# A change to a kernel

A Trainium2 kernel in Tile for eight cores. Each change is traced through the code before it is run; then its result is given, and at the end why.

## The reference

~~~python
import numpy as np
import jax
import jax.numpy as jnp
def _softmax(x, axis=-1):
    return jax.nn.softmax(x, axis=axis)
def _gelu(x):
    return jax.nn.gelu(x, approximate=True)
def _silu(x):
    return jax.nn.silu(x)
def _sigmoid(x):
    return jax.nn.sigmoid(x)
def _layernorm(x, axis=-1, eps=1e-05):
    m = jnp.mean(x, axis=axis, keepdims=True)
    v = jnp.var(x, axis=axis, keepdims=True)
    return (x - m) / jnp.sqrt(v + eps)
def _scatter_add(tgt, idx, src, axis=0):
    return tgt.at[idx].add(src)
def _segment_sum(src, seg, n):
    return jax.ops.segment_sum(src, seg, n)
kernel_name = 'mk_sandwich_d1_jaxref_r8_1c8e9f'
def setup_float32(seed: int=0):
    np.random.seed(seed)
    _w = jnp.asarray
    def _L0_attn_setup():
        import jax, jax.numpy as jnp
        import numpy as np
        import math
        D_MODEL = 256
        N_HEADS = 16
        D_HEAD = 128
        BATCH = 2
        SEQ = 256
        key = jax.random.key(0)
        ks = jax.random.split(key, 5)
        std = 0.02
        x = jax.random.normal(ks[0], (BATCH, SEQ, D_MODEL), dtype=jnp.float32)
        W_Q = std * jax.random.normal(ks[1], (N_HEADS, D_HEAD, D_MODEL), dtype=jnp.float32)
        W_K = std * jax.random.normal(ks[2], (N_HEADS, D_HEAD, D_MODEL), dtype=jnp.float32)
        W_V = std * jax.random.normal(ks[3], (N_HEADS, D_HEAD, D_MODEL), dtype=jnp.float32)
        W_O = std * jax.random.normal(ks[4], (N_HEADS, D_MODEL, D_HEAD), dtype=jnp.float32)
        return {'x': x, 'W_Q': W_Q, 'W_K': W_K, 'W_V': W_V, 'W_O': W_O}
    _L0_attn_in = _L0_attn_setup()
    def _L0_ffn_setup():
        import jax, jax.numpy as jnp
        import numpy as np
        TOP_K = 8
        key = jax.random.key(0)
        k1, k2, k3 = jax.random.split(key, 3)
        B, S, H, E = (4, 512, 256, 64)
        hidden_states = jax.random.normal(k1, (B, S, H), dtype=jnp.float32)
        router_weight = jax.random.normal(k2, (E, H), dtype=jnp.float32)
        router_bias = jnp.zeros((E,), dtype=jnp.float32)
        expert_bias = jax.random.normal(k3, (E, H), dtype=jnp.float32) * 0.1
        return {'hidden_states': hidden_states, 'router_weight': router_weight, 'router_bias': router_bias, 'expert_bias': expert_bias}
    _L0_ffn_in = _L0_ffn_setup()
    _d = {'L0_attn_x': _L0_attn_in['x'], 'L0_attn_W_Q': _L0_attn_in['W_Q'], 'L0_attn_W_K': _L0_attn_in['W_K'], 'L0_attn_W_V': _L0_attn_in['W_V'], 'L0_attn_W_O': _L0_attn_in['W_O'], 'L0_ffn_router_weight': _L0_ffn_in['router_weight'], 'L0_ffn_router_bias': _L0_ffn_in['router_bias'], 'L0_ffn_expert_bias': _L0_ffn_in['expert_bias']}
    _x0 = _d['L0_attn_x']
    _d['L0_attn_x'] = jax.random.normal(jax.random.fold_in(jax.random.key(0), 1), (4, 256, 256), dtype=_x0.dtype)
    del _x0
    return _d
def reference_float32(L0_attn_x, L0_attn_W_Q, L0_attn_W_K, L0_attn_W_V, L0_attn_W_O, L0_ffn_router_weight, L0_ffn_router_bias, L0_ffn_expert_bias):
    def _L0_attn_ref(x, W_Q, W_K, W_V, W_O):
        import jax, jax.numpy as jnp
        import numpy as np
        import math
        D_MODEL = 256
        N_HEADS = 16
        D_HEAD = 128
        BATCH = 2
        SEQ = 256
        d_head = W_Q.shape[1]
        seq_len = x.shape[1]
        scale = 1.0 / math.sqrt(d_head)
        q = jnp.einsum('bsd,hed->bhse', x, W_Q)
        k = jnp.einsum('bsd,hed->bhse', x, W_K)
        v = jnp.einsum('bsd,hed->bhse', x, W_V)
        scores = jnp.einsum('bhse,bhme->bhsm', q, k) * scale
        causal = jnp.triu(jnp.ones((seq_len, seq_len), dtype=bool), k=1)
        scores = jnp.where(causal, jnp.float32(-1000000000.0), scores)
        pattern = jax.nn.softmax(scores, axis=-1)
        z = jnp.einsum('bhsm,bhme->bhse', pattern, v)
        out = jnp.einsum('bhse,hde->bsd', z, W_O)
        return out
    def _L0_ffn_ref(hidden_states, router_weight, router_bias, expert_bias):
        import jax, jax.numpy as jnp
        import numpy as np
        TOP_K = 8
        B, S, H = hidden_states.shape
        flat = hidden_states.reshape(B * S, H)
        logits = jnp.einsum('th,eh->te', flat, router_weight) + router_bias
        scores = jax.nn.softmax(logits, axis=-1)
        topk_w, topk_idx = jax.lax.top_k(scores, TOP_K)
        gathered_bias = expert_bias[topk_idx]
        out = flat * jnp.sum(topk_w, axis=-1, keepdims=True) + jnp.einsum('tk,tkh->th', topk_w, gathered_bias)
        return out.reshape(B, S, H)
    x = L0_attn_x
    x = x + _layernorm(_L0_attn_ref(_layernorm(x, axis=-1), L0_attn_W_Q, L0_attn_W_K, L0_attn_W_V, L0_attn_W_O), axis=-1)
    x = x + _layernorm(_L0_ffn_ref(_layernorm(x, axis=-1), L0_ffn_router_weight, L0_ffn_router_bias, L0_ffn_expert_bias), axis=-1)
    return x
_drawn_inputs = setup_float32
def setup_float32(seed=0):
    import zlib
    import numpy as np
    out = dict(_drawn_inputs(seed))
    spreads = {'L0_ffn_router_bias': (0.0, 0.1)}
    factors = {}
    for name, (base, spread) in spreads.items():
        noise = np.random.default_rng([zlib.crc32(name.encode()), seed]).standard_normal(out[name].shape)
        drawn = base * np.exp(spread * noise) if base else spread * noise
        out[name] = jnp.asarray(drawn.astype(out[name].dtype))
    for name, factor in factors.items():
        out[name] = (out[name] * factor).astype(out[name].dtype)
    return out
def setup_inputs():
    return {k: jnp.asarray(v).astype(jnp.bfloat16) for k, v in setup_float32(0).items()}
def reference(**inputs):
    out = reference_float32(**{k: v.astype(jnp.float32) for k, v in inputs.items()})
    return jax.tree.map(lambda v: v.astype(jnp.bfloat16), out)
~~~

## The kernel

This version passes the check below.

~~~python
import contextlib
import math
import concourse.bass as bass
from concourse import mybir
from concourse.bass import Dst, RemoteDMATransfer
from concourse.kernels.custom_comms.operand import get_peer_info
from concourse.libnrt import ArmIdentity
from concourse.masks import make_identity
FP32 = mybir.dt.float32
BF16 = mybir.dt.bfloat16
ACT = mybir.ActivationFunctionType
ALU = mybir.AluOpType
AX = mybir.AxisListType
EPS = 1e-5
N_ARMS = 128
def input_shard_spec():
    return {
        "L0_attn_x": ("core_a", None, None),
        "L0_attn_W_Q": (("core_b", "hbm"), None, None),
        "L0_attn_W_K": (("core_b", "hbm"), None, None),
        "L0_attn_W_V": (("core_b", "hbm"), None, None),
        "L0_attn_W_O": (("core_b", "hbm"), None, None),
    }
def peers_of(arm):
    base = arm.logical - arm.logical % 8
    by_logical = {}
    for k in range(N_ARMS):
        a = ArmIdentity(k, n=N_ARMS)
        by_logical[a.logical] = a
    return [get_peer_info(arm.pa, by_logical[base + r].pa) for r in range(8)]
def split_mask(masks, per):
    free = 0xFFFF
    out = [0] * len(masks)
    for i in sorted(range(len(masks)), key=lambda i: bin(masks[i]).count("1")):
        got = 0
        for e in range(16):
            if got < per and (free & masks[i]) >> e & 1:
                out[i] |= 1 << e
                free &= ~(1 << e)
                got += 1
        assert got == per
    return out
ORDER = (
    "bn0.D bn1.D ag0.D ag1.D ln0.A ln1.A rs0.A rs1.A ap0.D ap1.D w.32 Tx0.P.0 Tx1.P.12 Ex00.D "
    "Ex01.D Ex02.D w.4 ka0.P.3 qk2.P.4 bn3.D Ek0.A bn2.D qk3.P.5 Eqk2.A ag3.D ag2.D qa0.P.6 "
    "Eqk3.D qk1.P.0 rs2.A v0.P.1 Eq0.A ap3.D Eqk1.A S3.P.2 ap2.D S0.P.3 S2.P.4 Ev0.A M30.D "
    "open.G Tx2.P.56 M00.D S1.P.0 Tx3.P M31.D X30.A w.1 v1.P.1 Ex10.D X00.A Ex11.D M10.D "
    "X31.A w.2 qk4.P.2 mow.D M20.D X10.A qk5.P.5 R3.D M01.D Ev1.A N30.G Eqk4.D v3.P.6 X01.A "
    "N31.G v2.P.3 M11.D X20.A R0.D maw.D S4.P.1 M21.D X11.A N00.G C3.P.2 Ev2.D qk6.P.0 X21.A "
    "N01.G qk7.P.4 R1.D E3.D Ev3.A N10.G Eqk6.D V3.P.3 Eqk5.A C0.P.2 N11.G R2.D M40.D Z3.A "
    "w.1 S6.P.6 E0.D Eqk7.A S5.P.0 N21.G M41.D C1.P.5 V0.P.3 X40.A N20.D S7.P.2 E1.D cew.G "
    "Z0.A C2.P.4 M60.D X41.A V1.P.1 M50.D O0.P.5 E2.D X60.A M51.D w.1 V2.P.3 cee.G R4.D X50.A "
    "Twr.P.4 Z1.D Z2.A M70.D O1.P M61.D N41.G X51.A O2.P M71.D O3.P X61.A R5.D N40.D N50.G "
    "g00.D X70.A w.2 C4.P.0 R6.D N51.D g01.A N60.G R70.D N61.D X71.A w.3 C5.P.1 N70.D sn0.G "
    "E4.D w.1 C70.P.3 E5.A C6.P.6 R71.D V4.P.2 N71.D E70.A Ewr.A V5.P.5 E6.D Z4.A C71.P.0 "
    "V70.P.1 Z5.A V6.P.3 E71.D O4.P.46 Z70.A Z6.A V71.P.2 O5.P Z71.A O6.P O71.P O70.P g11.D "
    "g10.A mox.D sn1.G w.4 Txo.P.5 Exo.A max.D cex.G w.4 raw.P.6 Eraw.A "
)
def kernel(tc, ins, outs):
    nc = tc.nc
    x, out = ins["L0_attn_x"], outs[0]
    wq, wk, wv, wo = (ins["L0_attn_W_" + n] for n in "QKVO")
    wr, rb, eb = ins["L0_ffn_router_weight"], ins["L0_ffn_router_bias"], ins["L0_ffn_expert_bias"]
    H, T, scale = 4, 4, 1.0 / math.sqrt(128.0)
    E_ = mybir.EngineType
    with (
        tc.sbuf_pool(name="cst", bufs=1) as cst,
        tc.sbuf_pool(name="wrk", bufs=8) as wrk,
        tc.sbuf_pool(name="sml", bufs=8) as sml,
        tc.psum_pool(name="ps", bufs=2) as ps,
        tc.manual_schedule(engines={E_.PE, E_.Activation, E_.DVE, E_.Pool, E_.SP}),
        contextlib.ExitStack() as stack,
    ):
        xr = cst.tile([128, T, 256], BF16, name="xr")
        xf = x.rearrange("b s d -> (b s) d")
        xl = xf.rearrange("(t p) d -> p t d", p=128)
        qT, kT, vT = (cst.tile([128, 2, 512], BF16, name=n) for n in ("qT", "kT", "vT"))
        oT = cst.tile([128, 1, 1024], BF16, name="oT")
        ew = cst.tile([128, 256], BF16, name="ew")
        rb_sb = cst.tile([128, 64], BF16, name="rb_sb")
        xo = cst.tile([128, 256], BF16, name="xo")
        nc.sync.dma_start(out=xr[:, 0], in_=xl[:, 0])
        nc.sync.dma_start(out=xr[:, 1], in_=xl[:, 1])
        nc.scalar.preload_act_table_set("natural_log_exp_and_others")
        nc.sync.dma_start_transpose(out=qT[:], in_=wq.rearrange("h e d -> (h e) d"))
        nc.sync.dma_start_transpose(out=kT[:], in_=wk.rearrange("h e d -> (h e) d"))
        nc.sync.dma_start(out=xr[:, 2:4], in_=xl[:, 2:4])
        nc.sync.dma_start_transpose(out=vT[:], in_=wv.rearrange("h e d -> (h e) d"))
        nc.sync.dma_start_transpose(out=oT[:], in_=wo.rearrange("h d e -> (h d) e"))
        nc.sync.dma_start(out=ew[0:64], in_=eb[:, :])
        nc.sync.dma_start(out=ew[64:128], in_=wr[:, :])
        nc.sync.dma_start(out=rb_sb[:], in_=rb[:].unsqueeze(0).to_broadcast([128, 64]))
        pid = nc.sync.partition_id()
        xv = xf.rearrange("(t q r) d -> q t r d", q=4, r=32)
        nc.sync.dma_start(
            out=xo[:], in_=xv[bass.ds(pid % 4, 1)].rearrange("q t r d -> (q t) r d"))
        epst = cst.tile([128, 1], FP32, name="epst")
        nc.vector.memset(epst[:], EPS)
        ident = cst.tile([128, 128], BF16, name="ident")
        make_identity(nc, ident[:])
        mask = cst.tile([128, 256], FP32, name="mask")
        nc.gpsimd.memset(mask[:], 0.0)
        nc.gpsimd.affine_select(
            out=mask[:, 128:256], in_=mask[:, 128:256], compare_op=ALU.is_ge, fill=-1e9,
            base=0, pattern=[[-1, 128]], channel_multiplier=1)
        nident = cst.tile([128, 128], BF16, name="nident")
        nc.gpsimd.tensor_scalar(nident[:], ident[:], -1.0, None, op0=ALU.mult)
        identf = cst.tile([128, 128], FP32, name="identf")
        nc.gpsimd.tensor_copy(identf[:], ident[:])
        recv = cst.tile([128, 4, 256], BF16, name="recv")
        fin = [cst.tile([128, 4, 256], BF16, name="fin%d" % a) for a in range(2)]
        for a in range(2):
            nc.gpsimd.memset(fin[a][:], 0.0)
        def bank(k, dt=FP32):
            return ps.tile(
                [128, 512 if dt == FP32 else 1024], dt, name="bank%d" % k, tag="bank%d" % k, bufs=1)
        def copy(eng, dst, src):
            (nc.scalar.copy if eng == "A" else nc.vector.tensor_copy)(dst, src)
        def moments(src, rows, name):
            s6 = sml.tile([rows, 6], FP32, name="s6" + name)
            nc.vector.bn_stats(s6[:], src)
            m2 = cst.tile([rows, 2], FP32, name="m2" + name)
            nc.vector.bn_aggr(m2[:], s6[:])
            return m2
        xn = cst.tile([128, T, 256], BF16, name="xn")
        xT = [cst.tile([128, 2, 256], BF16, name="xT%d" % b) for b in range(2)]
        mv = [cst.tile([128, 2, 2], FP32, name="mv%d" % b) for b in range(2)]
        rstd = [cst.tile([128, 2], FP32, name="rstd%d" % b) for b in range(2)]
        stage = [[cst.tile([128, 256], BF16, name="stage%d%d" % (b, t)) for t in range(2)]
                 for b in range(2)]
        ewc = cst.tile([128, 256], FP32, name="ewc")
        ebc = cst.tile([64, 256], BF16, name="ebc")
        xoc = cst.tile([128, 256], FP32, name="xoc")
        wrT = cst.tile([128, 2, 64], FP32, name="wrT")
        xoT = cst.tile([128, 2, 128], FP32, name="xoT")
        raw_xo = cst.tile([128, 64], FP32, name="raw_xo")
        vxe = cst.tile([128, 1], FP32, name="vxe")
        U = 2 * H
        B = {}
        W = {}
        ops = {}
        coll = []
        def op(name):
            def reg(f):
                ops[name] = f
                return f
            return reg
        def evac(dst, src):
            return lambda e: copy(e, dst() if callable(dst) else dst, src())
        def ln(b):
            s6 = {}
            for t in range(2):
                i = 2 * b + t
                @op("bn%d" % i)
                def _(e, i=i):
                    s6[i] = sml.tile([128, 6], FP32, name="st")
                    nc.vector.bn_stats(s6[i][:], xr[:, i])
                @op("ag%d" % i)
                def _(e, i=i, t=t):
                    nc.vector.bn_aggr(mv[b][:, t], s6[i][:])
                @op("ap%d" % i)
                def _(e, i=i, t=t):
                    (nc.gpsimd if e == "G" else nc.vector).tensor_scalar(
                        xn[:, i], xr[:, i], mv[b][:, t, 0:1], rstd[b][:, t:t + 1],
                        op0=ALU.subtract, op1=ALU.mult)
                @op("Tx%d" % i)
                def _(e, *banks, i=i, t=t):
                    if b == 0 and t == 0:
                        p = B["x00"] = bank(banks[0], BF16)
                        dst = [p[:, 0:128], p[:, 128:256]]
                    elif b == 0:
                        B["x01"], B["x02"] = (bank(k, BF16) for k in banks)
                        dst = [B["x01"][:, 0:128], B["x02"][:, 0:128]]
                    else:
                        if t == 0:
                            B["x10"], B["x11"] = (bank(k, BF16) for k in banks)
                        dst = [B["x1%d" % c][:, t * 128:(t + 1) * 128] for c in range(2)]
                    for c in range(2):
                        nc.tensor.transpose(
                            dst[c], xn[:, i, c * 128:(c + 1) * 128], ident[:])
            def rstd_of(name, lo, hi):
                lnv = sml.tile([128, 2], FP32, name="lnv")
                def ln_(e):
                    nc.scalar.activation(
                        lnv[:, lo:hi], mv[b][:, lo:hi, 1], ACT.Ln, bias=epst[:])
                def exp_(e):
                    nc.scalar.activation(rstd[b][:, lo:hi], lnv[:, lo:hi], ACT.Exp, scale=-0.5)
                return ln_, exp_
            if b == 0:
                for t in range(2):
                    ops["ln%d" % t], ops["rs%d" % t] = rstd_of("%d" % t, t, t + 1)
                ops["Ex00"] = evac(
                    xT[0][:, :, 0:128],
                    lambda: B["x00"][:, 0:256].rearrange("p (c s) -> p c s", c=2))
                for c in range(2):
                    ops["Ex0%d" % (c + 1)] = evac(
                        xT[0][:, c, 128:256], lambda c=c: B["x0%d" % (c + 1)][:, 0:128])
            else:
                both = rstd_of("2", 0, 2)
                ops["rs2"] = lambda e: [f(e) for f in both]
                for c in range(2):
                    ops["Ex1%d" % c] = evac(xT[1][:, c], lambda c=c: B["x1%d" % c][:, 0:256])
        def attention(u):
            b, h = divmod(u, H)
            q = wrk.tile([128, 2, 256], BF16, name="qk")
            P = [wrk.tile([128, 128 * (i + 1)], BF16, name="P%d" % i) for i in range(2)]
            N = [wrk.tile([128, 128 * (i + 1)], BF16, name="N%d" % i) for i in range(2)]
            S = [wrk.tile([128, 128 * (i + 1)], FP32, name="S%d" % i) for i in range(2)]
            nm = [sml.tile([128, 1], FP32, name="nm%d" % i) for i in range(2)]
            sm = sml.tile([128, 2], FP32, name="sm")
            rs = sml.tile([128, 2], FP32, name="rs")
            PT = wrk.tile([128, 384], BF16, name="PT")
            z = wrk.tile([128, 256], BF16, name="z")
            def project(p, n):
                for c in range(2):
                    nc.tensor.matmul(
                        p, (qT, kT)[n][:, c, h * 128:(h + 1) * 128], xT[b][:, c],
                        start=c == 0, stop=c == 1)
            @op("qk%d" % u)
            def _(e, k):
                p = B["qk%d" % u] = bank(k)
                for n in range(2):
                    project(p[:, n * 256:(n + 1) * 256], n)
            ops["Eqk%d" % u] = evac(q.rearrange("p n s -> p (n s)"), lambda: B["qk%d" % u][:])
            for n in range(2):
                @op("%sa%d" % ("qk"[n], u))
                def _(e, k, n=n):
                    p = B["%s%d" % ("qk"[n], u)] = bank(k)
                    project(p[:, 0:256], n)
                ops["E%s%d" % ("qk"[n], u)] = evac(
                    q[:, n], lambda n=n: B["%s%d" % ("qk"[n], u)][:, 0:256])
            @op("S%d" % u)
            def _(e, k):
                p = B["S%d" % u] = bank(k)
                nc.tensor.matmul(
                    p[:, 0:128], q[:, 0, 0:128], q[:, 1, 0:128], start=True, stop=True)
                nc.tensor.matmul(p[:, 128:384], q[:, 0, 128:256], q[:, 1], start=True, stop=True)
            def softmax(i, n):
                @op("M%d%d" % (u, i))
                def _(e):
                    nc.vector.tensor_tensor_reduce(
                        S[i][:], B["S%d" % u][:, i * 128:i * 128 + n], mask[:, 256 - n:256],
                        -scale, 3e38, op0=ALU.add, op1=ALU.min, accum_out=nm[i][:])
                @op("X%d%d" % (u, i))
                def _(e):
                    nc.scalar.activation(
                        P[i][:], S[i][:], ACT.Exp, bias=nm[i][:], scale=-1.0,
                        accum_out=sm[:, i:i + 1])
                @op("R%d%d" % (u, i))
                def _(e):
                    nc.vector.reciprocal(rs[:, i:i + 1], sm[:, i:i + 1])
                @op("N%d%d" % (u, i))
                def _(e):
                    if e == "G":
                        nc.gpsimd.tensor_tensor(
                            N[i][:], P[i][:], rs[:, i:i + 1].to_broadcast([128, n]), op=ALU.mult)
                    else:
                        nc.vector.tensor_scalar(
                            N[i][:], P[i][:], rs[:, i:i + 1], None, op0=ALU.mult)
            softmax(0, 128)
            softmax(1, 256)
            @op("R%d" % u)
            def _(e):
                nc.vector.reciprocal(rs[:], sm[:])
            blocks = [N[0][:], N[1][:, 0:128], N[1][:, 128:256]]
            def to_T(key, lo, hi):
                def f(e, k):
                    p = B[key] = bank(k, BF16)
                    for i in range(lo, hi):
                        nc.tensor.transpose(
                            p[:, (i - lo) * 128:(i - lo + 1) * 128], blocks[i], ident[:])
                ops["C" + key] = f
                ops["E" + key] = evac(
                    PT[:, lo * 128:hi * 128], lambda: B[key][:, 0:(hi - lo) * 128])
            to_T("%d" % u, 0, 3)
            to_T("%d0" % u, 0, 1)
            to_T("%d1" % u, 1, 3)
            def v(t):
                return W["v%d" % (2 * b + t)][:, h * 128:(h + 1) * 128]
            @op("V%d" % u)
            def _(e, k):
                p = B["V%d" % u] = bank(k)
                nc.tensor.matmul(p[:, 0:256], v(0), PT[:, 0:256], start=True, stop=False)
                nc.tensor.matmul(p[:, 128:256], v(1), PT[:, 256:384], start=False, stop=True)
            ops["Z%d" % u] = evac(z[:], lambda: B["V%d" % u][:, 0:256])
            for t in range(2):
                @op("V%d%d" % (u, t))
                def _(e, k, t=t):
                    p = B["V%d%d" % (u, t)] = bank(k)[:, 0:128]
                    for j in range(t + 1):
                        nc.tensor.matmul(
                            p, v(j), PT[:, (t + j) * 128:(t + j + 1) * 128],
                            start=j == 0, stop=j == t)
                ops["Z%d%d" % (u, t)] = evac(
                    z[:, t * 128:(t + 1) * 128], lambda t=t: B["V%d%d" % (u, t)])
            def out_proj(t):
                nc.tensor.matmul(
                    B["o%d" % b][t], z[:, t * 128:(t + 1) * 128],
                    oT[:, 0, h * 256:(h + 1) * 256],
                    start=h == 0 and (b == 1 or t == 0), stop=h == H - 1,
                    skip_group_check=True)
            @op("O%d" % u)
            def _(e, *banks):
                if banks:
                    p = [bank(k) for k in banks]
                    B["o%d" % b] = [p[0][:, 0:256], p[1][:, 0:256] if b else p[0][:, 256:512]]
                for t in range(2):
                    out_proj(t)
            for t in range(2):
                ops["O%d%d" % (u, t)] = lambda e, t=t: out_proj(t)
        for b in range(2):
            ln(b)
        for u in range(U):
            attention(u)
        for t in range(4):
            W["v%d" % t] = wrk.tile([128, 512], BF16, name="v")
            @op("v%d" % t)
            def _(e, k, t=t):
                p = B["v%d" % t] = bank(k)
                for c in range(2):
                    nc.tensor.matmul(
                        p[:], xT[t // 2][:, c, t % 2 * 128:(t % 2 + 1) * 128], vT[:, c],
                        start=c == 0, stop=c == 1)
            ops["Ev%d" % t] = evac(W["v%d" % t][:], lambda t=t: B["v%d" % t][:])
        def send(b, tiles):
            per = 2
            for arm in tc.SwitchCoreId([E_.Pool], n=N_ARMS):
                pe = peers_of(arm)
                rank = arm.logical % 8
                g, hg = rank // 4 * 4, rank % 4
                masks = split_mask([pe[g + r].peer_dma_mask for r in range(4) for _ in tiles], per)
                coll[0].remote_dma_fused([
                    RemoteDMATransfer(
                        dma_engine_mask=masks[r * len(tiles) + j],
                        src=stage[b][t][32 * r:32 * r + 32],
                        dst=Dst(recv[32 * (2 * b + t):32 * (2 * b + t) + 32, hg],
                                rid=pe[g + r].peer_routing_id,
                                pnc=pe[g + r].peer_pid, write_sem=coll[0].sems[b].sem))
                    for r in range(4) for j, t in enumerate(tiles)])
        for b in range(2):
            for t in range(2):
                ops["g%d%d" % (b, t)] = evac(stage[b][t][:], lambda b=b, t=t: B["o%d" % b][t])
        @op("open")
        def _(e):
            coll.append(stack.enter_context(tc.collective(
                replica_groups=[list(range(8))], shared_outs=[recv[:], fin[0][:], fin[1][:]],
                sems=4)))
        ops["sn0"] = lambda e: send(0, [0, 1])
        ops["sn1"] = lambda e: send(1, [0, 1])
        M2 = {}
        def centre(key, dst, src, rows):
            s6 = {}
            @op("mo" + key)
            def _(e):
                s6[0] = sml.tile([rows, 6], FP32, name="s6" + key)
                nc.vector.bn_stats(s6[0][:], src[:])
            @op("ma" + key)
            def _(e):
                M2[key] = cst.tile([rows, 2], FP32, name="m2" + key)
                nc.vector.bn_aggr(M2[key][:], s6[0][:])
            @op("ce" + key)
            def _(e):
                nc.gpsimd.tensor_scalar(dst[:], src[:], M2[key][:, 0:1], None, op0=ALU.subtract)
                if key == "x":
                    nc.gpsimd.tensor_scalar(
                        vxe[:], M2["x"][:, 1:2], 1.0 + EPS, None, op0=ALU.add)
        centre("w", ewc, ew, 128)
        centre("x", xoc, xo, 128)
        @op("cee")
        def _(e):
            nc.gpsimd.tensor_copy(ebc[:], ewc[0:64])
        @op("Twr")
        def _(e, k):
            p = B["wr"] = bank(k)
            for c in range(2):
                nc.tensor.transpose(
                    p[:, c * 128:(c + 1) * 128], ewc[:, c * 128:(c + 1) * 128], identf[:])
        ops["Ewr"] = evac(
            wrT[:], lambda: B["wr"][:, 0:256].rearrange("p (c e) -> p c e", c=2)[:, :, 64:128])
        @op("Txo")
        def _(e, k):
            p = B["xo"] = bank(k, BF16)
            for c in range(2):
                nc.tensor.transpose(
                    p[:, c * 128:(c + 1) * 128], xo[:, c * 128:(c + 1) * 128], ident[:])
        ops["Exo"] = evac(xoT.rearrange("p c e -> p (c e)"), lambda: B["xo"][:, 0:256])
        @op("raw")
        def _(e, k):
            p = B["raw"] = bank(k)
            for c in range(2):
                nc.tensor.matmul(
                    p[:, 0:64], xoT[:, c], wrT[:, c], start=c == 0, stop=c == 1)
        ops["Eraw"] = evac(raw_xo[:], lambda: B["raw"][:, 0:64])
        warm = bank(7)[:, 0:128]
        def warm_up(n):
            for _ in range(n):
                nc.tensor.matmul(warm, ident[:], ident[:], start=True, stop=True)
        for token in ORDER.split():
            name, eng, *banks = token.split(".")
            if name == "w":
                warm_up(int(eng))
            else:
                ops[name](eng, *[int(k) for k in "".join(banks)])
        mxo = M2["x"]
        rbf = cst.tile([128, 64], FP32, name="rbf")
        nc.vector.tensor_copy(rbf[:], rb_sb[:])
        warm_up(1)
        for b in range(2):
            coll[0].wait_inc(coll[0].sems[b], 16, acquire=[recv[:]])
        pa = [bank(c)[:, 0:128] for c in range(2)]
        for c in range(2):
            for r in range(4):
                nc.tensor.matmul(
                    pa[c], ident[:], recv[:, r, c * 128:(c + 1) * 128],
                    start=r == 0, stop=r == 3)
        paT = [bank(2 + c)[:, 0:128] for c in range(2)]
        for c in range(2):
            for r in range(4):
                nc.tensor.matmul(
                    paT[c], recv[:, r, c * 128:(c + 1) * 128], ident[:],
                    start=r == 0, stop=r == 3)
        warm_up(4)
        def tiny(name):
            return sml.tile([128, 1], FP32, name=name)
        def rsqrt(v, name, bias, scale=1.0):
            l1 = tiny("l" + name)
            nc.scalar.activation(l1[:], v, ACT.Ln, bias=bias, scale=scale)
            r1 = tiny("r" + name)
            nc.scalar.activation(r1[:], l1[:], ACT.Exp, scale=-0.5)
            return r1
        s6 = cst.tile([128, 2, 6], FP32, name="s6")
        for c in range(2):
            nc.vector.bn_stats(s6[:, c], pa[c])
        ma = cst.tile([128, 2], FP32, name="ma")
        nc.vector.bn_aggr(ma[:], s6[:])
        paTs = cst.tile([128, 256], FP32, name="paTs")
        nc.scalar.copy(paTs[:, 0:128], paT[0])
        lr, r = tiny("lr"), tiny("r")
        nc.scalar.activation(lr[:], ma[:, 1:2], ACT.Ln, bias=epst[:])
        nc.scalar.copy(paTs[:, 128:256], paT[1])
        nc.scalar.activation(r[:], lr[:], ACT.Exp, scale=-0.5)
        junk = cst.tile([128, 256], FP32, name="junk")
        cov = [tiny("cov%d" % c) for c in range(2)]
        for c in range(2):
            h = slice(c * 128, (c + 1) * 128)
            nc.vector.tensor_tensor_reduce(
                junk[:, h], pa[c], xoc[:, h], 2.0 / 256, 0.0, op0=ALU.mult, op1=ALU.add,
                accum_out=cov[c][:])
        cov2 = tiny("cov2")
        nc.vector.tensor_add(cov2[:], cov[0][:], cov[1][:])
        A = cst.tile([128, 256], FP32, name="A")
        v1 = tiny("v1")
        nc.vector.scalar_tensor_tensor(
            v1[:], r[:], -EPS, cov2[:], op0=ALU.mult, op1=ALU.add)
        def x1_half(c):
            h = slice(c * 128, (c + 1) * 128)
            nc.vector.scalar_tensor_tensor(
                A[:, h], pa[c], r[:], xo[:, h], op0=ALU.mult, op1=ALU.add)
        x1_half(0)
        r1 = rsqrt(v1[:], "b", vxe[:], r[:])
        raw = bank(4)
        for c in range(2):
            nc.tensor.matmul(
                raw[:, 0:64], paTs[:, c * 128:(c + 1) * 128], wrT[:, c],
                start=c == 0, stop=c == 1)
        warm_up(24)
        L1 = cst.tile([128, 64], FP32, name="L1")
        nc.vector.scalar_tensor_tensor(
            L1[:], raw[:, 0:64], r[:], raw_xo[:], op0=ALU.mult, op1=ALU.add)
        x1_half(1)
        L = cst.tile([128, 64], FP32, name="L")
        nc.vector.scalar_tensor_tensor(
            L[:], L1[:], r1[:], rbf[:], op0=ALU.mult, op1=ALU.add)
        nmx = tiny("nmx")
        nc.vector.tensor_reduce(nmx[:], L[:], axis=AX.X, op=ALU.max, negate=True)
        top = cst.tile([128, 8], FP32, name="top")
        nc.vector.max(top[:], L[:])
        e = cst.tile([128, 64], FP32, name="e")
        Z = tiny("Z")
        nc.scalar.activation(e[:], L[:], ACT.Exp, bias=nmx[:], accum_out=Z[:])
        R = cst.tile([128, 64], FP32, name="R")
        nc.vector.match_replace(R[:], top[:], L[:], -3e38)
        c1 = tiny("c1")
        nc.vector.tensor_scalar(
            c1[:], ma[:, 0:1], r[:], mxo[:, 0:1], op0=ALU.mult, op1=ALU.add)
        em = cst.tile([128, 64], BF16, name="em")
        sw = tiny("sw")
        nc.vector.scalar_tensor_tensor(
            em[:], R[:], -2.9e38, e[:], op0=ALU.is_le, op1=ALU.mult, accum_out=sw[:])
        Xn = cst.tile([128, 256], BF16, name="Xn")
        nc.scalar.activation(Xn[:], A[:], ACT.Identity, bias=c1[:], scale=-1.0)
        dg = cst.tile([128, 128], BF16, name="dg")
        nc.vector.tensor_scalar(dg[:], nident[:], sw[:], r1[:], op0=ALU.mult, op1=ALU.mult)
        pwT = bank(5, BF16)[0:64, 0:128]
        nc.tensor.transpose(pwT, em[:], ident[:])
        emT = cst.tile([64, 128], BF16, name="emT")
        nc.scalar.copy(emT[:], pwT)
        pf = bank(6)[:, 0:256]
        nc.tensor.matmul(pf, dg[:], Xn[:], start=True, stop=False)
        nc.tensor.matmul(pf, emT[:], ebc[:], start=False, stop=True)
        z2 = tiny("z2")
        nc.vector.tensor_scalar(z2[:], Z[:], Z[:], EPS, op0=ALU.mult, op1=ALU.mult)
        mr = tiny("mr")
        nc.vector.tensor_mul(mr[:], ma[:, 0:1], r[:])
        B = cst.tile([128, 256], FP32, name="B")
        nc.vector.tensor_scalar(B[:], A[:], mr[:], None, op0=ALU.subtract)
        ss = tiny("ss")
        sq = cst.tile([128, 256], FP32, name="sq")
        nc.scalar.activation(sq[:], pf, ACT.Square, accum_out=ss[:])
        rf = rsqrt(ss[:], "f", z2[:], 1.0 / 256)
        y = cst.tile([128, 256], BF16, name="y")
        nc.vector.scalar_tensor_tensor(
            y[:], pf, rf[:], B[:], op0=ALU.mult, op1=ALU.add)
        for arm in tc.SwitchCoreId([E_.Pool], n=N_ARMS):
            pe = peers_of(arm)
            rank = arm.logical % 8
            a, hg = rank // 4, rank % 4
            per = 4 if a == 0 else 2
            masks = split_mask([pe[0].peer_dma_mask] * 4, per)
            coll[0].remote_dma_fused([
                RemoteDMATransfer(
                    dma_engine_mask=masks[t],
                    src=y[32 * t:32 * t + 32],
                    dst=Dst(fin[a][32 * hg:32 * hg + 32, t],
                            rid=pe[0].peer_routing_id, pnc=pe[0].peer_pid,
                            write_sem=coll[0].sems[2 + a].sem))
                for t in range(4)])
            if rank == 0:
                coll[0].wait_inc(coll[0].sems[2], 4 * 16, acquire=[fin[0][:]])
                coll[0].wait_inc(coll[0].sems[3], 4 * 8, acquire=[fin[1][:]])
        ov = out.rearrange("b s d -> (b s) d").rearrange("(a n p) d -> a p n d", a=2, p=128)
        nc.sync.dma_start(out=ov[0], in_=fin[0][:])
        nc.sync.dma_start(out=ov[1], in_=fin[1][:])
~~~

## The check

Each version is built for the chip and then run in the instruction-level simulator with its race detector on. The run must end, and the outputs must be finite and agree with the reference within bounds. A version can fail by a data race, a semaphore race, a deadlock, NaN or inf, wrong values, a read of memory that it has not written, or a refusal by the build. The simulator fills memory that was never written with NaN and refuses most reads of bytes that still belong to an earlier tile. Tile gives a tile its slot at its first write; tiles of one tag take their slots in the order in which the code first writes them, while other ready work may be reordered; a deadlock over slots is found when the kernel is built.

## Change 1, to the kernel above

~~~diff
--- before.py
+++ after.py
@@ -528,6 +528,6 @@
             if rank == 0:
                 coll[0].wait_inc(coll[0].sems[2], 4 * 16, acquire=[fin[0][:]])
                 coll[0].wait_inc(coll[0].sems[3], 4 * 8, acquire=[fin[1][:]])
-        ov = out.rearrange("b s d -> (b s) d").rearrange("(a n p) d -> a p n d", a=2, p=128)
+        ov = out.rearrange("b s d -> (b s) d").rearrange("(a p n) d -> a p n d", a=2, p=128)
         nc.sync.dma_start(out=ov[0], in_=fin[0][:])
         nc.sync.dma_start(out=ov[1], in_=fin[1][:])
~~~

### Trace

1. One hunk. It alters only the view `ov` of `out`: from `"(a n p) d -> a p n d"` with `a=2, p=128` to `"(a p n) d -> a p n d"` with the same sizes. It touches the DRAM output and the two last stores `nc.sync.dma_start(out=ov[0], in_=fin[0][:])` and `ov[1]`. No tile, bank, tag or semaphore is touched.

2. Shapes. `out` has 4 batches of 256 rows over the whole output, and `out.rearrange("b s d -> (b s) d")` gives 1024 rows of 256. This must be so for a=2, p=128: n = 1024/256 = 4, which matches `fin[a]` of shape `[128, 4, 256]`. Under the new pattern n is again 4, and `ov[0]` is again `[128, 4, 256]`. The build sees equal shapes on both sides.

3. Row mapping. Old: element (a, p, n) is row a\*512 + n\*128 + p. New: row a\*512 + p\*4 + n. Examples for a=0: (p=0, n=1) was row 128, and becomes row 1; (p=1, n=0) was row 1, and becomes row 4; (p=64, n=2) was row 320, and becomes row 258; (p=127, n=3) is row 511 in both. Both maps are bijections onto rows 0..511, so all output bytes are written once, and none is out of bounds.

4. Question: which order does `fin` hold? The writes are `src=y[32 * t:32 * t + 32]` to `fin[a][32 * hg:32 * hg + 32, t]`. On rank with a = rank // 4 and hg = rank % 4, partition 32\*t + r of `y` lands at partition 32\*hg + r, slot t. So the token of `y` row (t, r) on core hg must be determined.

5. The token comes from `xo`: `xv = xf.rearrange("(t q r) d -> q t r d", q=4, r=32)`, read at `pid % 4`, flattened `q t r d -> (q t) r`. `xf` has the local 512 rows (T = 4 tiles of 128; the shard is along `core_a`), so t = 512/128 = 4. Partition 32\*t + r of `xo` is local row t\*128 + hg\*32 + r. It lands in `fin[a]` at partition p = 32\*hg + r, slot n = t. So (p, n) holds local row n\*128 + p.

6. Cross-check with the attention half: `send` sends `stage[b][t][32 * r:32 * r + 32]` to core g + r, into `recv[32 * (2 * b + t):..., hg]`. Stage row s of (b, t) is local row (2b+t)\*128 + s, so receiving core r has at partition 32\*(2b+t) + i the row (2b+t)\*128 + 32r + i. That agrees with `xo`, so `y` is indexed as step 5 says.

7. Consequence: the correct row of `fin[a][p, n]` within group a is n\*128 + p, the old view. The new view stores it at 4p + n. Core 0's partition 1, slot 0 holds token 1 and is written to row 4. Partition 0, slot 1 holds token 128 and goes to row 1. Few entries are fixed: 128n + p = 4p + n needs 127n = 3p, so only p=0,n=0 and p=127,n=3 in each half (n=1 gives p=42.33, n=2 gives 84.67). Thus 4 of 1024 rows are right.

8. Could the permutation be hidden by equal rows? Rows come from random `L0_attn_x`, and y contains x1 through `A` and `B`; differing tokens differ by order 1. No tolerance plausible for bf16 takes that.

9. Does something fail earlier? The two DMAs still read whole `fin` tiles, with the same acquires: `wait_inc(coll[0].sems[2], 4 * 16, acquire=[fin[0][:]])` and the `sems[3]` wait of 4\*8. The counts are untouched: group 0 with per=4, four cores, gives 64; group 1 with per=2 gives 32. The view on the DRAM side has a last dim of 256 contiguous bf16, 512 bytes; partition step 1024 elements, n step 256. The SBUF side's partition is dim 0, as the Trainium skill asks for DMA access patterns. On the DRAM side each partition's four rows are now contiguous, 2 KiB; legal.

10. Cores other than rank 0 store `fin` zeroed by `nc.gpsimd.memset(fin[a][:], 0.0)`, also under a bijection; finite, whichever core's output is compared. No NaN and no unwritten read is added.

11. Weighing: the only fault is the permuted store, certain on every schedule, with no ordering, space or legality change ahead of it. The forecast is a run that ends with finite outputs whose rows are shuffled within each half of 512, failing the comparison.

Verdict before the run: it gives wrong values (chance of passing: 2 in 100).

### Result

The version gave wrong values.

~~~text
AssertionError: relative error 1.284392e+00 > 2e-2
assert 1.2843922690882974 < 0.02
~~~

## Trying a fix

Step 7 found it: `fin[a][p, n]` holds row 128n + p but is stored at 4p + n, hence the relative error 1.284392 against 2e-2. The repair deals tokens 4i + hg to core hg, in `z`, `xo` and `fin` alike.

~~~diff
--- before.py
+++ after.py
@@ -92,5 +92,5 @@
         nc.sync.dma_start(out=rb_sb[:], in_=rb[:].unsqueeze(0).to_broadcast([128, 64]))
         pid = nc.sync.partition_id()
-        xv = xf.rearrange("(t q r) d -> q t r d", q=4, r=32)
+        xv = xf.rearrange("(t r q) d -> q t r d", q=4, r=32)
         nc.sync.dma_start(
             out=xo[:], in_=xv[bass.ds(pid % 4, 1)].rearrange("q t r d -> (q t) r d"))
@@ -283,5 +283,8 @@
                 nc.tensor.matmul(p[:, 0:256], v(0), PT[:, 0:256], start=True, stop=False)
                 nc.tensor.matmul(p[:, 128:256], v(1), PT[:, 256:384], start=False, stop=True)
-            ops["Z%d" % u] = evac(z[:], lambda: B["V%d" % u][:, 0:256])
+            ops["Z%d" % u] = evac(
+                z.rearrange("p (t r i) -> p t r i", t=2, r=4),
+                lambda: B["V%d" % u][:, 0:256].rearrange(
+                    "p (t i r) -> p t r i", t=2, r=4))
             for t in range(2):
                 @op("V%d%d" % (u, t))
@@ -293,5 +296,6 @@
                             start=j == 0, stop=j == t)
                 ops["Z%d%d" % (u, t)] = evac(
-                    z[:, t * 128:(t + 1) * 128], lambda t=t: B["V%d%d" % (u, t)])
+                    z[:, t * 128:(t + 1) * 128].rearrange("p (r i) -> p r i", r=4),
+                    lambda t=t: B["V%d%d" % (u, t)].rearrange("p (i r) -> p r i", r=4))
             def out_proj(t):
                 nc.tensor.matmul(
@@ -522,5 +526,5 @@
                     dma_engine_mask=masks[t],
                     src=y[32 * t:32 * t + 32],
-                    dst=Dst(fin[a][32 * hg:32 * hg + 32, t],
+                    dst=Dst(fin[a][32 * t:32 * t + 32, hg],
                             rid=pe[0].peer_routing_id, pnc=pe[0].peer_pid,
                             write_sem=coll[0].sems[2 + a].sem))
~~~

`stage` row 32r + i now holds token 4i + r, `xo` matches it, and local row 128t + 4i + hg lands at `fin` partition 32t + i, slot hg, which is 4p + n. Counts, masks and tile sizes stay. The new risk is a refusal of the permuted views, the three free dims of the whole `Z` copy above all; the heads' causal order is untouched. Chance of passing: 88 in 100.

The patched version passed the check.

The run confirms the whole patch together (it was not run on a chip); no run tested one hunk alone. It cures the fault and keeps the view `"(a p n) d -> a p n d"` and its four contiguous rows per partition. No wait or count is added. What it gives up is the plain order: the `z` copies of the eight attention units on a core (four heads in each of two batches) now read their PSUM columns at a step of 4. The views feared in the forecast were accepted.

## Why change 1 failed

A store's view must name for each partition and slot the row that the buffer's writers put there; equal shapes and a bijection do not secure that. The code settles this rule. Before the change, `"(a n p) d -> a p n d"` protected these lines by matching the order of the `xv` view and of the pushes into `fin`. A chip would be harmed too: the stores' addresses follow from the same view, so the same rows would land in the wrong places (not run).

The trace in hindsight. The forecast was right, by the right cause. Steps 3 to 7 decide it: the two row maps, the order in which `fin` is filled, and the mismatch. The recount agrees with the 4 of 1024 rows that keep their place and with the semaphore totals of 64 and 32. Step 8's guess that no tolerance would hide the shuffle is settled by the size of the error. Step 9's question about an earlier failure is settled too, since the message is a comparison of values. The patched version keeps the view and passes once the filling order follows it, which bears the cause out.

To carry over. When a rearrange pattern on a store changes the order of its grouped names, shapes can stay equal while rows move: take a partition and slot that the two patterns send to different rows, derive the row held there from the lines that fill the buffer, and compare it with the row the view writes.
